# A change to a kernel

A Trainium2 kernel in raw Bass. Each change is traced through the code before it is run; then its result is given, and at the end why.

## The inputs

From the reference program:

~~~python
kernel_name = 'mk_adaln_attn_ffn_d1_seqx_r8_7fe160'
~~~

The reference program's inputs, by name, type and shape:

~~~text
x: float32 [128, 32, 512]
itok_B_0_15: int32 [128]
itok_B_8_3872: int32 [128]
L0_cond_weights: float32 [16, 32, 32]
L0_attn_Wq_c: float32 [192, 512]
L0_attn_bq_c: float32 [192]
L0_attn_Wq_up: float32 [6144, 192]
L0_attn_bq_up: float32 [6144]
L0_attn_Wkv_c: float32 [128, 512]
L0_attn_bkv_c: float32 [128]
L0_attn_Wkv_up: float32 [8192, 64]
L0_attn_bkv_up: float32 [8192]
L0_attn_Wo: float32 [512, 128]
L0_attn_bo: float32 [512]
L0_cond2_log_dt: float32 [32]
L0_cond2_C: float32 [32, 64, 2]
L0_cond2_log_A_real: float32 [32, 64]
L0_cond2_A_imag: float32 [32, 64]
L0_cond2_D: float32 [32]
L0_ffn_qweight: int32 [512, 384]
L0_ffn_weight_scale: float32 [512, 1]
L0_ffn_weight_zero_point: float32 [512, 1]
L0_ffn_bias: float32 [512]
~~~

## The kernel

This version passes the check below. Parts that the changes do not touch are left out, as marked.

~~~python
from contextlib import ExitStack
import math
import concourse.bass as bass
from concourse import mybir
F32 = mybir.dt.float32
F32R = mybir.dt.float32r
I32 = mybir.dt.int32
ALU = mybir.AluOpType
ACT = mybir.ActivationFunctionType
AX = mybir.AxisListType
P = 128
B, C, T = 128, 32, 512
NH = 32
QL, KVL, NOPE, ROPE, VH = 192, 64, 128, 64, 128
QH = NOPE + ROPE
NCOND = 16
NMODE = 64
TT = T // P
QUADS = NH // 4
NPAIR = NH // 2
SCALE = 1.0 / math.sqrt(QH)
HALF = T // 2
SB = 16
ST = SB * C
HT = ST // 2
NS = B // SB
GH = NH // 2
GP = GH // 2
NU = 2 * NS
# ... lines 30 to 52 left out
def exp_begun(dve, chain, x, k, poly):
    chain(dve.tensor_scalar(x, x, -87.0, 88.3, ALU.max, ALU.min))
    chain(dve.tensor_scalar(k, x, LOG2E, MAGIC, ALU.mult, ALU.add))
    chain(dve.tensor_scalar(k, k, MAGIC, None, ALU.subtract))
# ... lines 57 to 72 left out
def reduce_angle(dve, chain, theta, k):
    chain(dve.tensor_scalar(k, theta, INV_2PI, MAGIC, ALU.mult, ALU.add))
    chain(dve.tensor_scalar(k, k, MAGIC, None, ALU.subtract))
# ... lines 76 to 78 left out
    chain(dve.tensor_scalar(k, k, MAGIC, -2 * math.pi, ALU.subtract, ALU.mult))
# ... lines 80 to 83 left out
        self.nc, self.at = nc, -(-nc.sbuf_base // 32) * 32
    def room(self, nbytes):
        at, self.at = self.at, self.at + nbytes
# ... lines 87 to 92 left out
def build(nc, d, out):
    mem = Memory(nc)
    scratch_taps = [nc.dram_tensor(f"taps_scratch{n}", (C, KROW), F32, kind="Internal").ap() for n in range(3)]
    ps = mem.ctx.enter_context(nc.psum_tensor("ps", [P, 8, 512], F32))
# ... lines 97 to 104 left out
    row_stat = t("row_stat", [P, 4, 2 * GP])
# ... lines 106 to 112 left out
    kv = t("kv", [P, ST])
    ctok = t("ctok", [P, 4, KVL])
    KB = 1024
# ... lines 116 to 118 left out
    h_at = m.room(8 * KB)
    wcT_at = m.room(12 * KB)
# ... lines 121 to 128 left out
    ph_at = m.room(8 * KB)
    mix = t("mix", [P, 2, P], at=mix_at)
    x_in = [t(f"x_in{n}", [P, 2, T], at=at) for n, at in enumerate((x_at, h_at + 4 * KB))]
    h_high = t("h_high", [P, 2, TT, HT], F32R, at=qt_at + 16 * KB)
    h_low = t("h_low", [P, 2, TT, HT], F32R, at=qt_at + 24 * KB)
    q_high, q_low = ([t(f"q_{part}{n}", [P, ST], F32R, at=(q_at + (2 * k + n) * 2 * KB if n < 2 else h_at + 2 * k * KB))
                      for n in (0, 2, 1)] for k, part in enumerate(("high", "low")))
    wcT_high = t("wcT_high", [P, TT, 3, P], F32R, at=wcT_at)
    wcT_low = t("wcT_low", [P, TT, 3, P], F32R, at=wcT_at + 6 * KB)
# ... lines 138 to 143 left out
    qt = t("qt", [P, GH, ST], at=qt_at)
    z_high = t("z_high", [P, 4, GP, P], F32R, at=zh_at)
    z_low = t("z_low", [P, 4, GP, P], F32R, at=zl_at)
    pT = t("pT", [P, 4, GH, C], at=ph_at)
    sc = t("sc", [P, 4, GH, C], at=sc_at)
    wq_nope = t("wq_nope", [P, NH, QL + 1], at=zl_at - 128)
    wv = t("wv", [P, NH, KVL], at=ph_at)
# ... lines 151 to 171 left out
        at = small_at[0]
        small_at[0] += -(-4 * math.prod(shape[1:]) // 32) * 32
        assert small_at[0] <= zl_at - 128
        return t(name, shape, dt, at=at)
# ... lines 176 to 184 left out
    theta = o_sum[:, :, 64:128]
    g_t = theta[:, :, 0:LA]
    taps = theta[0:LA, :, 0:LC]
    taps_high = theta[0:LA, :, LC:2 * LC].bitcast(F32R)
# ... lines 189 to 196 stand in the diff
    len_i = t("len_i", [P, B], I32, at=wcT_at + 10 * KB)
    len_f = t("len_f", [P, B], at=wcT_at + 10 * KB + 512)
    zp = t("zp", [P, TT], at=wcT_at + 11 * KB)
    wf = [t(f"wf{n}", [P, T], at=at) for n, at in enumerate((h_at + 4 * KB, h_at + 6 * KB, x_at + 2 * KB, wcT_at))]
    wo_raw = t("wo_raw", [P, TT, VH], at=x_at)
    woT_high = t("woT_high", [VH, T], F32R, at=x_at + 2 * KB)
    less_zr = t("less_zr", [P, TT], at=wcT_at + 11 * KB + 64)
# ... lines 204 to 211 left out
    toep_low = [t(f"toep_low{n}", [P, T], F32R, at=(q_at + 2 * n * KB if n < 4 else h_at + (2 * n - 8) * KB))
                for n in range(R)]
    toep_far = [t(f"toep_far{n}", [P, P], at=at) for n, at in enumerate(
# ... lines 215 to 227 left out
    y_sum = [t(f"y_sum{n}", [B, 1], at=wcT_at + 11 * KB + 128 + 32 * n) for n in range(2)]
# ... lines 229 to 233 left out
    attention_names = ("x_loaded h_ready h_high_done h_low_done q_ready kv_ready "
                       "qca_ready q_high_done q_crossed q_done q_copied kv_done ct_ready ct_done t_ready qt_done s_ready s_taken "
                       "max_done sub_done exp_done sum_done inv_done norm_done turn_done z_ready "
                       "zh_done zl_done out_done part_done o_done o_last qt_last").split()
    taps_names = ("ssm_in step ssm_const zero_ready sin_go sin_done par_ready par_turned parT_done turn_go turn_sin "
                  "decay_go decay_done pool_step gf_ready taps_ready taps_done taps_stored").split()
    ffn_names = "un_ready ffn_in wo_in len_in one_ready row_in wf_ready wfT_ready wfT_done c_done oh_early ol_early woT_ready woT_high_done woT_done".split()
    channel_names = ("bias2_in xb_done oh_done ol_done a_ready x1_done x1b_done b_ready x1T_far_done x1T_high_done x1T_done conv_ready y_done "
                     "yh_done yl_done yl_last f_half res_half f_ready f_scaled sum_taken f_rested res_done").split()
    s = {n: mem.sem(n) for n in weight_names + attention_names + taps_names + ffn_names + channel_names}
    gather_in = [mem.sem(f"gather_in{n}") for n in range(2)]
    ring_x = [mem.sem(f"ring_x{n}") for n in range(RX)]
    ring_toep = [mem.sem(f"ring_toep{n}") for n in range(R)]
# ... lines 247 to 252 stand in the diff
    SBANK = (BS, BS + 1, BX, BT)
    LAT_BANK = (BO, BX) + (BO,) * (QUADS - 2)
    TURN_BANK = (BS,) + (BZ,) * (QUADS - 1)
# ... lines 256 to 275 stand in the diff
    th_of = lambda hs: theta[:, hs, :].rearrange("p h (x c) -> p h x c", x=4)
    def x_arrived(i):
        return s[("x_loaded", "x1_loaded")[i % 2]], 16 * (i // 2 + 1)
    def mix_of(i):
# ... lines 280 to 285 left out
    with nc.Block() as block:
        @block.sync
        def _(sp):
# ... lines 289 to 315 left out
            for k in range(2, NS):
                load_x(2 * k)
                if k == 5:
                    sp.wait_ge(s["taps_done"], 5)
                    for n, part in enumerate((taps_high, taps_low, taps)):
# ... lines 321 to 330 left out
            sp.wait_ge(s["t_ready"], GH * LAST)
# ... lines 332 to 336 left out
            sp.wait_ge(s["t_ready"], GH * NU)
# ... lines 338 to 361 left out
            sp.wait_ge(s["out_done"], NU)
# ... lines 363 to 368 left out
            for n in range(2):
                cols = slice(HALF * (1 - n), HALF * (2 - n))
# ... lines 371 to 375 left out
        def _(pool):
# ... lines 377 to 390 left out
            for b in range(4):
                rows = slice(32 * b, 32 * b + 32)
                pool.memset(set_of[rows, :], float(b)).then_inc(s["delta_ready"], 1)
                pool.tensor_copy(delta[rows, :], ident[rows, rows]).then_inc(s["delta_ready"], 1)
# ... lines 395 to 402 left out
            def mixing(i):
# ... lines 404 to 409 left out
                pool.tensor_tensor(mix_of(i)[:].rearrange("p g (b e) -> p g b e", b=4),
                                   gathered[i % 2][:].unsqueeze(2).broadcast_to([P, 2, 4, C]),
# ... lines 412 to 480 left out
            pool.wait_ge(s["t_ready"], GH * LAST)
# ... lines 482 to 489 left out
            pool.tensor_tensor(o_low[0][:, :, 0:EARLY], o_sum[:, 0:4, 0:EARLY], f(o_high[0][:, :, 0:EARLY]),
                               ALU.subtract).then_inc(s["ol_early"], 1)
# ... lines 492 to 497 left out
            for c in range(C + LAG):
# ... lines 499 to 502 left out
                if 0 <= c - 2 < C - 1:
# ... lines 504 to 507 left out
                    pool.tensor_tensor(y_low[q][:], y[q][:], f(y_high[q][:]), ALU.subtract).then_inc(s["yl_done"], 1)
# ... lines 509 to 511 left out
        def _(pe):
# ... lines 513 to 516 left out
            def mixed_x(i):
                pe.wait_ge(*x_arrived(i))
                pe.wait_ge(s["mix_ready"], i + 1)
                if i >= 2 and i % 2 == 0:
                    pe.wait_ge(s["zl_done"], 8 * (i - 2) + 7)
                elif i >= 2:
                    pe.wait_ge(s["s_taken"], 4 * (i - 2) + 2)
# ... lines 524 to 533 left out
            def project_ca(k):
                if k == 0:
                    pe.wait_ge(s["wcT_done"], 2)
                for tt in range(TT):
                    if tt % 2 == 0:
                        pe.wait_ge(s["h_low_done"], 4 * k + 3 + tt // 2)
                    mm = three(ps[:, BZ + 1, :], wcT_high[:, tt, 1, :], wcT_low[:, tt, 1, :], h_high[:, :, tt, :],
                               h_low[:, :, tt, :], tt == 0, tt == TT - 1)
                mm.then_inc(s["qca_ready"], 1)
            def project_ab(k):
                if k >= 1:
                    pe.wait_ge(s["s_taken"], 4 * (2 * k - 1) + 3)
                for tt in range(TT):
                    mm = three(ps[:, BX, :], wcT_high[:, tt, 0, :], wcT_low[:, tt, 0, :], h_high[:, :, tt, :],
                               h_low[:, :, tt, :], tt == 0, tt == TT - 1)
                mm.then_inc(s["q_ready"], 1)
            def project_kv(k):
                if k == 0:
                    pe.wait_ge(s["wcT_done"], 3)
                for tt in range(TT):
                    mm = three(ps[:, BZ, :], wcT_high[:, tt, 2, :], wcT_low[:, tt, 2, :], h_high[:, :, tt, :],
                               h_low[:, :, tt, :], tt == 0, tt == TT - 1)
                mm.then_inc(s["kv_ready"], 1)
            def turn_latent(k):
# ... lines 558 to 560 left out
                else:
                    pe.wait_ge(s["zl_done"], 16 * k)
                for g in range(4):
                    mm = pe.transpose(ps[:, BZ + 1, 64 * g:64 * g + 64], kv[0:64, g * P:(g + 1) * P], ident[0:64, 0:64])
# ... lines 565 to 587 left out
            def turned_weights(g):
# ... lines 589 to 596 left out
                for p in range(2):
                    for k, src in enumerate((lat[g % 2][:, p, :], wq_rope[:, 2 * g + p, :])):
                        for c in range(3):
                            for e in range(2):
                                rows, part = slice(64 * e, 64 * e + 64), (c + e) % 3
                                mm = pe.matmul(ps[rows, TURN_BANK[g] + p, c * P + 64 * k:c * P + 64 * k + 64],
                                               src[rows, 64 * part:64 * part + 64], ident[rows, rows], start=True,
                                               stop=True)
                mm.then_inc(s["fold_ready"], 1)
            def values_weights(n):
# ... lines 607 to 612 left out
                for p in range(4 * n, 4 * n + 4):
                    mm = pe.transpose(ps[:, BX, (p % 4) * P:(p % 4 + 1) * P],
                                      wv[:, 2 * p:2 * p + 2, :].rearrange("v h c -> v (h c)"), ident[:])
                mm.then_inc(s["wvT_ready"], 1)
            def turned_par():
# ... lines 618 to 620 left out
                for n in range(4):
                    mm = pe.transpose(ps[:, BO, n * C:(n + 1) * C], par[:, n, :], ident[0:C, 0:C])
                mm.then_inc(s["par_turned"], 1)
            def fold(u, j0, j1):
                k, g = u // 2, u % 2
                if j0 == 0:
                    pe.wait_ge(s["q_high_done"], 2 * k + 2)
                    if u >= 2:
                        pe.wait_ge(s["zl_done"], 8 * (u - 1))
                    if u >= 1:
                        pe.wait_ge(s["s_taken"], 4 * u)
                def both(j, weights, moving, c, start=False, stop=False):
                    for e in range(2):
                        rows = slice(64 * e, 64 * e + 64)
                        mm = pe.matmul(ps[:, fold_bank(u, j) + e, :], weights[rows, (GH * g + j) // 2, c, :],
                                       moving[c][rows, :], start=start, stop=stop)
                        if stop:
                            mm.then_inc(s["t_ready"], 1)
                def by_high(j):
                    if j >= 4:
# ... lines 641 to 650 stand in the diff
                        both(j, m_high, q_high, c, start=(c == 0))
                        both(j, m_low, q_high, c)
                def by_low(j):
                    if g == 0 and j == 0:
                        pe.wait_ge(s["q_done"], 2 * k + 2)
                    both(j, m_high, q_low, 0)
                    both(j, m_high, q_low, 2)
                    if g == 0 and j == 0:
                        pe.wait_ge(s["q_copied"], 2 * k + 2)
                    both(j, m_high, q_low, 1, stop=True)
                for j in range(j0, j1, 2):
                    by_high(j)
                    by_low(j)
            def scores(u, n):
                pe.wait_ge(s["qt_done"], qt_count(u + 1, 0))
# ... lines 666 to 669 left out
                if n == 2:
                    if u == 0:
                        pe.wait_ge(s["wvT_done"], 4)
                    else:
                        pe.wait_ge(s["zl_done"], 8 * (u - 1) + 3)
                if n == 3 and u >= 1:
                    pe.wait_ge(s["zl_done"], 8 * (u - 1) + 5)
                for b in range(4):
# ... lines 678 to 691 stand in the diff
                    pe.wait_ge(s["turn_done"], turned(n))
                    for b in range(4):
                        rows = slice(32 * b, 32 * b + 32)
                        for e in range(2):
                            mm = pe.matmul(ps[64 * e:64 * e + 64, z_bank(u, m_, b), P * n:P * n + P], ctok[rows, n, :],
                                           probs(rows, n, e), start=True, stop=True)
                mm.then_inc(s["z_ready"], 1)
            def values(u, m_):
                v = u + 1
                if m_ == 0:
                    pe.wait_ge(s["ct_done"], u // 2 + 1)
                    pe.wait_ge(s["kv_done"], min(NS, v // 2 + 1))
                    pe.wait_ge(s["q_done"], 2 * min(NS, v // 2 + 1))
                    if u == 0:
                        pe.wait_ge(s["parT_done"], 1)
                        pe.wait_ge(s["wvT_done"], 4)
                        pe.wait_ge(s["fold_done"], QUADS)
                    else:
                        pe.wait_ge(s["part_done"], u)
# ... lines 711 to 734 stand in the diff
                    pe.wait_ge(s["zl_done"], 8 * u + 2 * n + 4)
                for a in (2 * n, 2 * n + 1):
                    p = GP * g + a
                    mm = three(ps[:, BO, :], wvT_high[:, p, :], wvT_low[:, p, :], z_high[:, :, a, :], z_low[:, :, a, :],
                               a == 0, a == GP - 1 and u < LAST - 1)
                if n == 3:
                    mm.then_inc(s["out_done"], 1)
            def output_last_high():
                pe.wait_ge(s["zl_done"], 8 * LAST + 4)
                for a in range(4):
                    three(ps[:, BO, :], wvT_high[:, GP + a, :], wvT_low[:, GP + a, :], z_high[:, :, a, :], z_low[:, :, a, :],
                          False, False)
            def output_last_low(half):
                pe.wait_ge(s["zl_done"], 8 * LAST + 4 + 2 * half + 2)
                part = lambda tile, a: tile[:, :, a, 64 * half:64 * half + 64]
                for a in range(4, GP):
                    mm = three(ps[:, BO, :].rearrange("p (n c) -> p n c", n=4)[:, :, 64 * half:64 * half + 64],
                               wvT_high[:, GP + a, :], wvT_low[:, GP + a, :], part(z_high, a), part(z_low, a),
                               False, half == 1 and a == GP - 1)
                if half == 1:
                    mm.then_inc(s["out_done"], 1)
            def tap_products(n):
                pe.wait_ge(s["gf_ready"], 1)
                if n == 0:
                    pe.wait_ge(s["zl_done"], 64)
                else:
                    pe.wait_ge(s["s_taken"], 4 * 8 + 3)
# ... lines 762 to 765 left out
            def turned_ffn(k):
                pe.wait_ge(s["wf_ready"], TT)
                if k == 0:
                    pe.wait_ge(s["zl_done"], 8 * (LAST - 1))
                if k == 1:
                    pe.wait_ge(s["s_taken"], 4 * (LAST - 1) + 3)
                if k == 2:
                    pe.wait_ge(s["ct_done"], NS)
                if k == 3:
                    pe.wait_ge(s["wfT_done"], 2)
                for n in range(TT):
                    mm = pe.transpose(ps[:, FFN_BANK[k], n * P:(n + 1) * P], wf[n][:, k * P:(k + 1) * P], ident[:])
# ... lines 778 to 784 stand in the diff
            def first_mixing(i):
                for g in (2 * i, 2 * i + 1):
                    pe.wait_ge(s["chooser_ready"], g + 1)
                    for k in range(4):
# ... lines 789 to 792 left out
            for _ in range(BUSY):
                pe.matmul(ps[:, BO, :], busy[:, 0:P], busy[:], start=True, stop=True)
# ... lines 795 to 798 left out
            for m_ in range(3):
                for t_ in range(TT):
                    mm = pe.transpose(ps[:, BS + m_, t_ * P:(t_ + 1) * P], wc_raw[:, m_, t_ * P:(t_ + 1) * P], ident[:])
# ... lines 802 to 807 left out
            pe.transpose(ps[:, BO, 0:NH], bq_raw[:, 0:NOPE], ident[0:NH, 0:NH])
            pe.matmul(ps[64:P, BO, 64:64 + NH], bq_raw[:, NOPE:QH], ident[0:NH, 0:NH], start=True, stop=True)
            pe.matmul(ps[:, BO, 100:101], bkv_raw[:, NOPE:NOPE + VH], ones[:], start=True,
# ... lines 811 to 820 left out
            for g in range(4):
                fold(0, 4 * g, 4 * g + 4)
# ... lines 823 to 829 left out
            for u in range(1, LAST):
                if u == 1:
                    for j in range(2):
                        fold(u, 4 * j, 4 * j + 4)
                        turned_weights(6 + j)
                    turned_par()
                    fold(u, 8, 16)
                    values(0, 0)
                    scores(1, 0)
                    scores(1, 1)
                    values(0, 1)
                    scores(1, 2)
                    scores(1, 3)
                else:
                    fold(u, 0, 14)
                    values(u - 1, 0)
                    fold(u, 14, 16)
                    values(u - 1, 1)
                    for n in range(4):
                        scores(u, n)
                output(u - 1, 0)
                i = u + 1
                if u % 2 == 1 and i < 2 * NS:
                    mixed_x(i)
                    mixed_x(i + 1)
                    output(u - 1, 1)
                    output(u - 1, 2)
# ... lines 857 to 859 left out
                    output(u - 1, 3)
                else:
                    output(u - 1, 1)
# ... lines 863 to 867 left out
                    output(u - 1, 2)
                    if u == LAST - 1:
                        turned_ffn(1)
                    output(u - 1, 3)
                    if u == LAST - 1:
                        turned_ffn(2)
# ... lines 874 to 894 stand in the diff
                output_last_low(half)
            def attention_out(c):
                q, g, j = c % 2, (c // 4) % 2, c % 4
                pe.wait_ge(s["ol_done"], c // 4 + 1)
                if c < 4:
                    pe.wait_ge(s["ol_early"], 1)
                if c == 0:
                    pe.wait_ge(s["woT_done"], 1)
                    pe.wait_ge(s["zl_done"], 8 * NU)
# ... lines 904 to 908 left out
                pe.matmul(a, o_low[g][:, j, :], woT_high[:], start=False, stop=True).then_inc(s["a_ready"], 1)
            def turned(c):
                q = c % 2
                pe.wait_ge(s["x1_done"], c + 1)
# ... lines 913 to 919 stand in the diff
            def convolved(c):
                q = c % 2
                pe.wait_ge(s["x1T_done"], c + 1)
                pe.wait_ge(s["x1T_far_done"], c + 1)
# ... lines 924 to 926 left out
                for e in range(TT - 1):
                    rows = slice(e * P, (e + 1) * P)
                    high, low = (tile[q][:, 0:TT - e, :].rearrange("p t b -> p (t b)") for tile in (x1T_high, x1T_low))
                    three(ps[:, 4 + q, e * P:T], toep_high[c % R][:, rows], toep_low[c % R][:, rows], high, low, e == 0, False)
# ... lines 931 to 949 left out
            def projected_last():
# ... lines 951 to 953 left out
                for n, (weights, width) in enumerate(((wfT_b, HALF + 2), (wfT_a, HALF))):
# ... lines 955 to 970 left out
        def _(act):
# ... lines 972 to 985 left out
            def projected_ca(k):
# ... lines 987 to 989 left out
                act.activation(q_high[2][:], ps[:, BZ + 1, :], ACT.Identity,
# ... lines 991 to 993 left out
            def projected_ab(k):
                act.wait_ge(s["q_ready"], k + 1)
                act.activation(q_high[0][:], ps[:, BX, :], ACT.Identity,
# ... lines 997 to 999 left out
            def projected_kv(k):
                act.wait_ge(s["kv_ready"], k + 1)
                act.activation(kv[:], ps[:, BZ, :], ACT.Identity, bias=bkv_c[:, 0:1]).then_inc(s["kv_done"], 1)
            def latent(k):
                act.wait_ge(s["ct_ready"], k + 1)
                act.copy(ctok[:].rearrange("p g c -> p (g c)"), ps[:, BZ + 1, 0:4 * KVL]).then_inc(s["ct_done"], 1)
# ... lines 1006 to 1019 left out
            def decay_exp(c):
                act.wait_ge(s["decay_go"], c + 1)
                act.activation(turns, turns, ACT.Exp).then_inc(s["decay_done"], 1)
            def fold(u, j0, j1):
                if u == 0 and j0 == 0:
                    act.wait_ge(s["wcT_ready"], 3)
                    act.wait_ge(s["taps_stored"], 48)
                    act.wait_ge(s["bias_done"], 2)
                for j in range(j0, j1):
                    h = GH * (u % 2) + j
                    if j in BY_DVE and 1 <= u < LAST:
                        continue
                    if u < 2 and j % 4 == 0:
                        act.wait_ge(s["mb_done"], 2 * (h // 4) + 2)
                    act.wait_ge(s["t_ready"], GH * u + j + 1)
                    act.activation(qt[:, j, :], ps[:, fold_bank(u, j) + j % 2, :], ACT.Identity,
                                   bias=m_bias[:, h:h + 1]).then_inc(s["qt_done"], 1)
# ... lines 1037 to 1046 stand in the diff
                    act.wait_ge(s["fold_ready"], QUADS)
                    act.wait_ge(s["h_ready"], 4)
                    act.wait_ge(s["par_turned"], 1)
                for b in range(b0, b1):
                    act.copy(z_part(z_high, m_, b), z_made(u, m_, b)).then_inc(s["zh_done"], 1)
            def part_taken(u):
# ... lines 1053 to 1056 left out
                if u % 2 == 0:
                    act.activation(tile, ps[:, BO, :], ACT.Identity, bias=bv_sum[:, 0:1]).then_inc(s["part_done"], 1)
                else:
                    act.copy(tile, ps[:, BO, :]).then_inc(s["part_done"], 1)
            def output(n):
                first = SB * (NS - 1) + 8 * n
                act.activation(o_sum[:, :, first:first + 8].rearrange("p c b -> p b c"),
                               ps[:, BO, n * HT:(n + 1) * HT].rearrange("p (b c) -> p b c", b=8), ACT.Identity,
                               bias=bv_sum[:, 0:1]).then_inc(s["o_last"], 1)
            def ffn_high(k):
                act.wait_ge(s["wfT_ready"], k + 1)
                if k == 0:
                    act.wait_ge(s["t_ready"], GH * LAST)
                act.copy(wfT_a[:, k, :], ps[:, FFN_BANK[k], 0:HALF]).then_inc(s["wfT_done"], 1)
                act.copy(wfT_b[:, k, 0:HALF], ps[:, FFN_BANK[k], HALF:T]).then_inc(s["wfT_done"], 1)
# ... lines 1072 to 1075 left out
            def wo_high():
                act.wait_ge(s["woT_ready"], 1)
                act.copy(woT_high[:], ps[:, BX, :]).then_inc(s["woT_high_done"], 1)
            act.wait_ge(s["const_ready"], 2)
            act.copy(warm[:], ones[:])
            for m_ in range(3):
                act.wait_ge(s["wcT_ready"], m_ + 1)
                act.copy(wcT_high[:, :, m_, :],
                         ps[:, BS + m_, :].rearrange("p (t n) -> p t n", t=TT)).then_inc(s["wcT_high_done"], 1)
# ... lines 1085 to 1094 left out
            for g in range(4):
                fold(0, 4 * g, 4 * g + 4)
# ... lines 1097 to 1099 left out
                act.copy(wvT_high[:, 4 * g:4 * g + 4, :].rearrange("p a n -> p (a n)"),
                         ps[:, BX, :]).then_inc(s["wvT_high_done"], 1)
                if g == 0:
                    act.wait_ge(s["sin_go"], 1)
                    act.activation(sin1[:], ang[:], ACT.Sin).then_inc(s["sin_done"], 1)
                    act.activation(sin2[:], ang[:], ACT.Sin, scale=0.5).then_inc(s["sin_done"], 1)
                    act.activation(warm[:], ones[:], ACT.Exp)
            lat_taken(7)
            latent(0)
            for n in range(2):
                fold(1, 4 * n, 4 * n + 2)
                soft(0, 2 * n)
                fold(1, 4 * n + 2, 4 * n + 4)
                soft(0, 2 * n + 1)
                weights_high(6 + n)
            fold(1, 8, 10)
            act.wait_ge(s["par_turned"], 1)
            act.copy(parT[:].rearrange("p a h -> p (a h)"), ps[:, BO, 0:4 * C]).then_inc(s["parT_done"], 1)
            fold(1, 10, 16)
            for u in range(1, LAST):
                if u >= 2:
                    fold(u, 0, 2)
                    if u % 2 == 0:
                        soft(u - 1, 3)
                    fold(u, 2, 4)
                    part_taken(u - 2)
                    fold(u, 4, 6)
                    if u == 8:
                        decay_exp(1)
                    fold(u, 6, 10)
                    if u == 8:
                        decay_exp(2)
                    fold(u, 10, 12)
# ... lines 1133 to 1135 left out
                    fold(u, 12, 14)
                    if u == LAST - 1:
                        ffn_float(2)
                    values(u - 1, 0, 0, 3)
                    fold(u, 14, 16)
                    values(u - 1, 0, 3, 4)
# ... lines 1142 to 1145 left out
                else:
                    values(0, 0, 0, 4)
                values(u - 1, 1, 0, 4)
# ... lines 1149 to 1165 left out
                else:
                    for n in range(4):
                        soft(u, n)
                        if u == LAST - 1:
# ... lines 1170 to 1191 stand in the diff
            act.activation(o_high[0][:, :, EARLY:].rearrange("p c b -> p b c"),
                           ps[:, BO, :].rearrange("p (b c) -> p b c", b=SB)[:, :, 0:4], ACT.Identity,
                           bias=bv_sum[:, 0:1]).then_inc(s["oh_done"], 1)
            act.wait_ge(s["ol_done"], 1)
            output(0)
            output(1)
# ... lines 1198 to 1220 left out
        def _(dve):
            rows = lambda n: flat(sc[:, n]).rearrange("p (r c) -> p r c", c=C)
            stat = lambda n: row_stat[:, n, :]
            wide = lambda n: stat(n).unsqueeze(2).broadcast_to([P, 2 * GP, C])
# ... lines 1225 to 1229 left out
            def mixed_low(i):
                for n in range(2):
                    dve.wait_ge(s["h_high_done"], 2 * i + n + 1)
                    dve.tensor_tensor(h_low[:, i % 2, 2 * n:2 * n + 2, :].rearrange("p a n -> p (a n)"),
                                      ps[:, MIX_BANK(i, n), :],
                                      f(h_high[:, i % 2, 2 * n:2 * n + 2, :].rearrange("p a n -> p (a n)")),
                                      ALU.subtract).then_inc(s["h_low_done"], 1)
            def projected_ca(k):
                dve.wait_ge(s["q_high_done"], 2 * k + 1)
                dve.scalar_tensor_tensor(out=q_low[2][:], in0=ps[:, BZ + 1, :], scalar=bq_c[:, 1:2], in1=f(q_high[2][:]),
                                         op0=ALU.add, op1=ALU.subtract).then_inc(s["q_done"], 1)
                dve.wait_ge(s["q_done"], 2 * k + 1)
                dve.tensor_copy(q_low[1][64:P, :], f(q_low[2][0:64, :])).then_inc(s["q_copied"], 1)
            def projected_ab(k):
                dve.wait_ge(s["q_high_done"], 2 * k + 2)
                dve.scalar_tensor_tensor(out=q_low[0][:], in0=ps[:, BX, :], scalar=bq_c[:, 0:1], in1=f(q_high[0][:]),
                                         op0=ALU.add, op1=ALU.subtract).then_inc(s["q_done"], 1)
                dve.wait_ge(s["q_done"], 2 * k + 2)
                dve.tensor_copy(q_low[1][0:64, :], f(q_low[0][64:P, :])).then_inc(s["q_copied"], 1)
            def weights_low(g):
                dve.wait_ge(s["fold_high"], g + 1)
                pair = lambda tile: tile[:, 2 * g:2 * g + 2].rearrange("p a c n -> p a (c n)")
                dve.tensor_tensor(pair(m_low), ps[:, TURN_BANK[g]:TURN_BANK[g] + 2, 0:3 * P], f(pair(m_high)),
                                  ALU.subtract).then_inc(s["fold_done"], 1)
            def take_scores(u, n):
                dve.wait_ge(s["s_ready"], 4 * u + n + 1)
                dve.transpose(flat(sc[:, n]), ps[:, SBANK[n], :]).then_inc(s["s_taken"], 1)
            def below_max(u, n):
                dve.wait_ge(s["s_taken"], 4 * u + n + 1)
                dve.tensor_reduce(stat(n), rows(n), AX.X, ALU.max).then_inc(s["max_done"], 1)
                dve.wait_ge(s["max_done"], 4 * u + n + 1)
                dve.tensor_tensor(rows(n), rows(n), wide(n), ALU.subtract).then_inc(s["sub_done"], 1)
            def normalised(u, n):
                dve.wait_ge(s["exp_done"], 4 * u + n + 1)
                dve.tensor_reduce(stat(n), rows(n), AX.X, ALU.add).then_inc(s["sum_done"], 1)
                dve.wait_ge(s["sum_done"], 4 * u + n + 1)
                dve.reciprocal(stat(n), stat(n)).then_inc(s["inv_done"], 1)
                dve.wait_ge(s["inv_done"], 4 * u + n + 1)
                dve.tensor_tensor(rows(n), rows(n), wide(n), ALU.mult).then_inc(s["norm_done"], 1)
                dve.wait_ge(s["norm_done"], 4 * u + n + 1)
                dve.transpose(flat(pT[:, n]), flat(sc[:, n])).then_inc(s["turn_done"], 1)
            def values(u, m_, b0, b1):
                for b in range(b0, b1):
                    dve.wait_ge(s["zh_done"], 8 * u + 4 * m_ + b + 1)
                    dve.tensor_tensor(z_part(z_low, m_, b), z_made(u, m_, b), f(z_part(z_high, m_, b)),
                                      ALU.subtract).then_inc(s["zl_done"], 1)
            def late_head(u, j):
                h = GH * (u % 2) + j
                dve.wait_ge(s["t_ready"], GH * u + j + 1)
                dve.tensor_scalar(qt[:, j, :], ps[:, fold_bank(u, j) + j % 2, :], m_bias[:, h:h + 1], None,
                                  ALU.add).then_inc(s["qt_last"], 1)
            def angle_step(c, k):
                hs = slice(HC * c, HC * c + HC)
# ... lines 1283 to 1290 left out
                if k == 3:
                    chain(dve.tensor_scalar(tu, tu, MAGIC, None, ALU.subtract))
# ... lines 1293 to 1300 left out
                if k == 9:
                    chain(dve.tensor_scalar(tu, tu, MAGIC, -2 * math.pi, ALU.subtract, ALU.mult))
# ... lines 1303 to 1315 left out
            def values_low(n):
                dve.wait_ge(s["wvT_high_done"], n + 1)
                dve.tensor_tensor(wvT_low[:, 4 * n:4 * n + 4, :].rearrange("p a n -> p (a n)"), ps[:, BX, :],
                                  f(wvT_high[:, 4 * n:4 * n + 4, :].rearrange("p a n -> p (a n)")),
                                  ALU.subtract).then_inc(s["wvT_done"], 1)
# ... lines 1321 to 1356 left out
            for m_ in range(2):
                dve.wait_ge(s["wcT_high_done"], m_ + 1)
                dve.tensor_tensor(wcT_low[:, :, m_, :], ps[:, BS + m_, :].rearrange("p (t n) -> p t n", t=TT),
                                  f(wcT_high[:, :, m_, :]), ALU.subtract).then_inc(s["wcT_done"], 1)
# ... lines 1361 to 1363 left out
            dve.tensor_tensor(wcT_low[:, :, 2, :], ps[:, BS + 2, :].rearrange("p (t n) -> p t n", t=TT),
                              f(wcT_high[:, :, 2, :]), ALU.subtract).then_inc(s["wcT_done"], 1)
            dve.wait_ge(s["bias_ready"], 1)
            dve.tensor_copy(wq_nope[:, :, QL], ps[:, BO, 0:NH]).then_inc(s["bq_copied"], 1)
            dve.tensor_copy(m_bias[64:P, :], ps[64:P, BO, 64:64 + NH]).then_inc(s["bias_done"], 1)
            dve.tensor_copy(bv_sum[:], ps[:, BO, 100:101]).then_inc(s["bias_done"], 1)
# ... lines 1370 to 1403 left out
            chain(dve.reciprocal(kk[:], t1[:]))
            chain(dve.tensor_tensor(t1[:], w_im[:], a_imag[:], ALU.mult))
            chain(dve.tensor_tensor(t2[:], w_re[:], ea, ALU.mult))
            chain(dve.tensor_tensor(t1[:], t1[:], t2[:], ALU.subtract))
# ... lines 1408 to 1417 left out
            chain(dve.tensor_tensor(w_re[:], t1[:], t2[:], ALU.subtract))
# ... lines 1419 to 1439 left out
            for u in range(1, LAST):
# ... lines 1441 to 1448 left out
                if u == LAST - 1:
# ... lines 1450 to 1452 left out
                    chain(dve.tensor_scalar(less_zr[:], less_zr[:], MAGIC, -1.0, ALU.subtract, ALU.mult))
# ... lines 1454 to 1462 left out
                late_head(u, GH - 3)
                if u == 1:
                    late_head(u, GH - 1)
                    values(0, 0, 0, 4)
                else:
                    values(u - 1, 0, 0, 2)
                    late_head(u, GH - 1)
                    values(u - 1, 0, 2, 4)
                values(u - 1, 1, 0, 4)
# ... lines 1472 to 1497 left out
                if u == 8:
                    taps_taken(1)
                    dve.wait_ge(s["taps_done"], 2)
                    dve.tensor_tensor(taps[0:1, :, 0], taps[0:1, :, 0], d_row[:], ALU.add).then_inc(s["taps_done"], 1)
                    dve.wait_ge(s["taps_done"], 3)
# ... lines 1503 to 1556 stand in the diff
            for k in range(TT):
                chain(dve.tensor_scalar(mask[:, k, :], len_f[:], l_pos[:, 0:1], float(P * k), ALU.subtract, ALU.is_gt))
            dve.wait_ge(s["oh_done"], 1)
            dve.scalar_tensor_tensor(out=o_low[0][:, :, EARLY:].rearrange("p c b -> p b c"),
                                     in0=ps[:, BO, :].rearrange("p (b c) -> p b c", b=SB)[:, :, 0:4],
                                     scalar=bv_sum[:, 0:1],
                                     in1=f(o_high[0][:, :, EARLY:]).rearrange("p c b -> p b c"), op0=ALU.add,
                                     op1=ALU.subtract).then_inc(s["ol_done"], 1)
            dve.wait_ge(s["c_done"], 1)
            def split(g):
                dve.wait_ge(s["oh_done"], g + 1)
                dve.tensor_tensor(o_low[g % 2][:], o_sum[:, 4 * g:4 * g + 4, :], f(o_high[g % 2][:]),
                                  ALU.subtract).then_inc(s["ol_done"], 1)
            for c in range(C + LAG):
# ... lines 1571 to 1581 left out
                if 0 <= c - 2 < C:
# ... lines 1583 to 1588 left out
                    if c - 2 == C - 1:
                        dve.wait_ge(s["yh_done"], C)
                        dve.wait_ge(s["f_ready"], C - 2)
                        dve.tensor_tensor(y_low[q][:], y[q][:], f(y_high[q][:]), ALU.subtract).then_inc(s["yl_last"], 1)
                if 0 <= c - 1 < C:
# ... lines 1594 to 1597 left out
                    dve.tensor_tensor(x1T_low[q][:].rearrange("p t b -> p (t b)"), ps[:, 2 + q, :],
                                      f(x1T_high[q][:]).rearrange("p t b -> p (t b)"),
                                      ALU.subtract).then_inc(s["x1T_done"], 1)
# ... lines 1601 to 1623 left out
            for n in range(2):
                cols = slice(HALF * (1 - n), HALF * (2 - n))
# ... lines 1626 to 1652 left out
~~~

## The check

Each version is built for the chip and then run in the instruction-level simulator with its race detector on. The run must end, and the outputs must be finite and agree with the reference within bounds. A version can fail by a data race, a semaphore race, a deadlock, NaN or inf, wrong values, a read of memory that it has not written, or a refusal by the build. The simulator fills memory that was never written with NaN and refuses most reads of bytes that still belong to an earlier tile.

## Change 1, to the kernel above

~~~diff
--- before.py
+++ after.py
@@ -189,8 +189,9 @@
     taps_low = theta[32:32 + LA, :, 0:LC].bitcast(F32R)
     turns = o_sum[:, :, 48:64].rearrange("p (h x) c -> p h x c", x=4)
     R, RX = 6, 10
-    sc_last = t("sc_last", [P, 4, 2, GH // 2, C], at=wcT_at)
-    pT_last = [t(f"pT_last{n}", [P, 4, GH // 2, C], at=at) for n, at in enumerate((h_at + 4 * KB, ph_at))]
+    sc_last = t("sc_last", [P, 4, 4 * (GH // 4), C], at=wcT_at)
+    pT_last = [t(f"pT_last{n}", [P, 4, GH // 4, C], at=at + 2 * KB * (n % 2)) for n, at in
+               enumerate((h_at + 4 * KB, h_at + 4 * KB, ph_at, ph_at))]
     qw = t("qw", [P, TT, 3 * P], I32, at=wcT_at)
     un = [t(f"un{n}", [P, P, 4], I32, at=wcT_at + (6 + 2 * n) * KB) for n in range(2)]
     mask = t("mask", [P, TT, B], at=wcT_at + 8 * KB)
@@ -247,6 +248,7 @@
     stored = [mem.sem(f"stored{n}") for n in range(3)]
     BT, BS, BZ, BO, BX = 0, 2, 4, 6, 7
     ZBANK = ((BZ, BZ + 1, BX, BO), (BT, BT + 1, BZ, BZ + 1))
+    LATE_ZBANK = ((BX, BZ, BZ + 1, BO), (BZ, BZ + 1, BT, BS))
     LAST_ZBANK = ((BT, BT + 1, BS, BS + 1), (BZ, BZ + 1, BX, BT))
     FOLD_BANK = (BT, BS)
     CHOSEN_BANK = (BZ + 1, BX)
@@ -256,20 +258,19 @@
     MIX_BANK = lambda i, e: (BS + e if i % 2 else BT + e if i == 0 else (BT + 1, BZ)[e])
     TAP_BANK = (BZ, BX)
     FFN_BANK = (BZ, BX, BZ + 1, BZ)
-    LAST_SBANK = ((BS, BS + 1), (BZ, BZ + 1))
+    LAST_SBANK = (BX, BZ, BX, BT + 1)
     LAST = NU - 1
     LAG = 3
     BUSY = 4
     BY_DVE = (GH - 3, GH - 1)
     qt_count = lambda u, j: GH * u + j - 2 * max(0, min(u, LAST) - 1) - (sum(h < j for h in BY_DVE) if 1 <= u < LAST else 0)
-    z_bank = lambda u, m_, b: (LAST_ZBANK if u == LAST else ZBANK)[m_][b]
+    z_bank = lambda u, m_, b: (LAST_ZBANK if u == LAST else LATE_ZBANK if u == LAST - 1 else ZBANK)[m_][b]
     z_part = lambda tile, m_, b: tile[:, :, 4 * m_:4 * m_ + 4, 32 * b:32 * b + 32]
     z_made = lambda u, m_, b: ps[:, z_bank(u, m_, b), :].rearrange("p (n a c) -> p n a c", n=4, c=C)
-    fold_bank = lambda u, j: FOLD_BANK[(j // 2 + (u == LAST and j >= GH // 2)) % 2]
+    fold_bank = lambda u, j: FOLD_BANK[j // 2 % 2]
     f_bank = lambda c: 6 if c < C - 2 else 2 if c == C - 2 else 0
     flat = lambda ap: ap.rearrange("p a n -> p (a n)")
-    pT_two = lambda h, m_: pT_last[h][:, 2 * m_:2 * m_ + 2].rearrange("p n a c -> p n (a c)")
-    two_of = lambda tile, u, m_: tile[:, 2 * m_:2 * m_ + 2, u - LAST].rearrange("p n a c -> p n (a c)")
+    q_flat = lambda q: sc_last[:, q].rearrange("p a c -> p (a c)")
     EARLY = B - SB
     by_h = lambda n, hs: parT[:, n, hs].unsqueeze(2).unsqueeze(3).broadcast_to([P, HC, 4, LA])
     by_l = lambda tile: tile[:].rearrange("p (x c) -> p x c", x=4).unsqueeze(1).broadcast_to([P, HC, 4, LA])
@@ -641,10 +642,6 @@
                         pe.wait_ge(s["qt_done"], qt_count(u, j - 2))
                     if u < 2 and j % 4 == 0:
                         pe.wait_ge(s["fold_done"], (GH * g + j) // 4 + 1)
-                    if u == LAST and j == GH // 2:
-                        pe.wait_ge(s["s_taken"], 4 * LAST + 4)
-                    if u == LAST and j == GH // 2 + 2:
-                        pe.wait_ge(s["zl_done"], 8 * (LAST - 1) + 6)
                     for c in (0, 2, 1):
                         if c == 1 and g == 0 and j == 0:
                             pe.wait_ge(s["q_crossed"], 2 * k + 2)
@@ -678,14 +675,18 @@
                     tok = slice((4 * n + b) * C, (4 * n + b + 1) * C)
                     mm = pe.matmul(ps[32 * b:32 * b + 32, SBANK[n], :], kv[:, tok], qt[:, :, tok], start=True, stop=True)
                 mm.then_inc(s["s_ready"], 1)
-            def scores_half(h, n):
-                pe.wait_ge(s["qt_done"], qt_count(LAST, 8 * h + 8))
-                if n == 0 and h == 1:
-                    pe.wait_ge(s["zl_done"], 8 * LAST)
-                for b in range(4):
-                    tok = slice((4 * n + b) * C, (4 * n + b + 1) * C)
-                    mm = pe.matmul(ps[32 * b:32 * b + 32, LAST_SBANK[h][n // 2], 256 * (n % 2):256 * (n % 2) + 256], kv[:, tok],
-                                   qt[:, 8 * h:8 * h + 8, tok], start=True, stop=True)
+            def scores_last(q):
+                pe.wait_ge(s["qt_done"], qt_count(LAST, 4 * q + 4))
+                if q == 0:
+                    pe.wait_ge(s["wfT_done"], 2 * TT)
+                    pe.wait_ge(s["s_taken"], 4 * LAST)
+                if q == 2:
+                    pe.wait_ge(s["zl_done"], 8 * (LAST - 1) + 1)
+                for n in range(4):
+                    for b in range(4):
+                        tok = slice((4 * n + b) * C, (4 * n + b + 1) * C)
+                        mm = pe.matmul(ps[32 * b:32 * b + 32, LAST_SBANK[q], P * n:P * n + P], kv[:, tok],
+                                       qt[:, 4 * q:4 * q + 4, tok], start=True, stop=True)
                 mm.then_inc(s["s_ready"], 1)
             def value_block(u, m_, turned, probs):
                 for n in range(4):
@@ -711,24 +712,34 @@
                     if u == 8:
                         pe.wait_ge(s["taps_done"], 2)
                     if u == LAST - 1:
-                        pe.wait_ge(s["wfT_done"], 2 * TT)
+                        pe.wait_ge(s["s_taken"], 4 * LAST + 2)
                 else:
                     if v == LAST:
-                        pe.wait_ge(s["qt_done"], qt_count(LAST, 6))
+                        pe.wait_ge(s["qt_done"], qt_count(LAST, GH - 1))
+                        pe.wait_ge(s["zl_done"], 8 * u + 3)
                     else:
                         pe.wait_ge(s["qt_done"], qt_count(v, GH - 2))
                         pe.wait_ge(s["qt_last"], 2 * v - 1)
-                    pe.wait_ge(s["zl_done"], 8 * u + 2)
+                        pe.wait_ge(s["zl_done"], 8 * u + 2)
                 value_block(u, m_, lambda n: 4 * u + n + 1, lambda rows, n, e: pT[rows, n, 8 * m_ + e:8 * m_ + 8:2, :])
             def values_last(h):
                 if h == 0:
                     pe.wait_ge(s["qt_done"], qt_count(NU, 0))
+                    pe.wait_ge(s["zl_done"], 8 * LAST)
+                    pe.wait_ge(s["s_taken"], 4 * NU)
                 else:
-                    pe.wait_ge(s["s_taken"], 4 * NU + 4)
                     pe.wait_ge(s["woT_done"], 1)
                     pe.wait_ge(s["zl_done"], 8 * LAST + 1)
-                value_block(LAST, h, lambda n: 4 * LAST + 4 * h + 2 * (n // 2) + 2,
-                            lambda rows, n, e: pT_last[h][rows, n, e:8:2, :])
+                for q in (2 * h, 2 * h + 1):
+                    pe.wait_ge(s["turn_done"], 4 * LAST + q + 1)
+                    for n in range(4):
+                        for b in range(4):
+                            rows = slice(32 * b, 32 * b + 32)
+                            for e in range(2):
+                                o = P * n + 64 * (q % 2)
+                                mm = pe.matmul(ps[64 * e:64 * e + 64, z_bank(LAST, h, b), o:o + 64], ctok[rows, n, :],
+                                               pT_last[q][rows, n, e:4:2, :], start=True, stop=True)
+                mm.then_inc(s["z_ready"], 1)
             def output(u, n):
                 g = u % 2
                 if n % 2 == 0:
@@ -778,7 +789,7 @@
                 mm.then_inc(s["wfT_ready"], 1)
             def turned_wo():
                 pe.wait_ge(s["wo_in"], 16)
-                pe.wait_ge(s["zl_done"], 8 * LAST)
+                pe.wait_ge(s["s_taken"], 4 * LAST + 3)
                 for n in range(TT):
                     mm = pe.transpose(ps[:, BX, n * P:(n + 1) * P], wo_raw[:, n, :], ident[:])
                 mm.then_inc(s["woT_ready"], 1)
@@ -874,21 +885,23 @@
                         turned_ffn(3)
                     if u == 8:
                         tap_products(1)
-            fold(LAST, 0, 8)
+            fold(LAST, 0, 6)
+            scores_last(0)
+            fold(LAST, 6, 10)
+            scores_last(1)
+            fold(LAST, 10, 12)
             values(LAST - 1, 0)
-            for n in range(4):
-                scores_half(0, n)
+            fold(LAST, 12, 14)
+            scores_last(2)
+            fold(LAST, 14, 16)
             values(LAST - 1, 1)
-            fold(LAST, 8, 12)
+            scores_last(3)
+            output(LAST - 1, 0)
+            output(LAST - 1, 1)
             turned_wo()
-            fold(LAST, 12, 16)
-            output(LAST - 1, 0)
-            for n in range(4):
-                scores_half(1, n)
-            output(LAST - 1, 1)
-            values_last(0)
             output(LAST - 1, 2)
             output(LAST - 1, 3)
+            values_last(0)
             output_last_high()
             values_last(1)
             for half in range(2):
@@ -913,7 +926,7 @@
                 if c >= 2:
                     pe.wait_ge(s["x1T_done"], c - 1)
                 else:
-                    pe.wait_ge(s["s_taken"], 4 * NU + 4)
+                    pe.wait_ge(s["s_taken"], 4 * NU)
                 for t_ in range(TT):
                     mm = pe.transpose(ps[:, 2 + q, t_ * P:(t_ + 1) * P], x1[q][:, t_ * P:(t_ + 1) * P], ident[:])
                 mm.then_inc(s["b_ready"], 1)
@@ -1037,10 +1050,9 @@
             def soft(u, n):
                 act.wait_ge(s["sub_done"], 4 * u + n + 1)
                 act.activation(flat(sc[:, n]), flat(sc[:, n]), ACT.Exp, scale=SCALE).then_inc(s["exp_done"], 1)
-            def soft_two(u, m_):
-                act.wait_ge(s["sub_done"], 4 * u + 2 * m_ + 2)
-                act.activation(two_of(sc_last, u, m_), two_of(sc_last, u, m_), ACT.Exp,
-                               scale=SCALE).then_inc(s["exp_done"], 2)
+            def soft_last(q):
+                act.wait_ge(s["sub_done"], 4 * LAST + q + 1)
+                act.activation(q_flat(q), q_flat(q), ACT.Exp, scale=SCALE).then_inc(s["exp_done"], 1)
             def values(u, m_, b0, b1):
                 act.wait_ge(s["z_ready"], 2 * u + m_ + 1)
                 if u == 0 and m_ == 0 and b0 == 0:
@@ -1170,22 +1182,20 @@
                             ffn_high(n)
             fold(LAST, 0, 4)
             part_taken(LAST - 2)
-            fold(LAST, 4, 8)
+            fold(LAST, 4, 10)
+            soft_last(0)
+            soft_last(1)
+            fold(LAST, 10, 12)
             values(LAST - 1, 0, 0, 4)
-            values(LAST - 1, 1, 0, 4)
-            fold(LAST, 8, 10)
-            soft_two(LAST, 0)
-            fold(LAST, 10, 12)
-            soft_two(LAST, 1)
+            fold(LAST, 12, 16)
+            values(LAST - 1, 1, 0, 2)
+            soft_last(2)
+            values(LAST - 1, 1, 2, 4)
             wo_high()
-            fold(LAST, 12, 16)
-            values(LAST, 0, 0, 1)
-            soft_two(NU, 0)
-            values(LAST, 0, 1, 3)
-            soft_two(NU, 1)
-            values(LAST, 0, 3, 4)
+            soft_last(3)
+            values(LAST, 0, 0, 4)
             act.wait_ge(s["o_done"], NS - 1)
-            act.wait_ge(s["s_ready"], 4 * NU + 4)
+            act.wait_ge(s["s_ready"], 4 * NU)
             act.copy(o_high[0][:, :, 0:EARLY], o_sum[:, 0:4, 0:EARLY]).then_inc(s["oh_early"], 1)
             values(LAST, 1, 0, 4)
             act.wait_ge(s["out_done"], NU)
@@ -1503,54 +1513,43 @@
                     dve.tensor_copy(taps_high, taps).then_inc(s["taps_done"], 1)
                     dve.wait_ge(s["taps_done"], 4)
                     dve.tensor_tensor(taps_low, taps, f(taps_high), ALU.subtract).then_inc(s["taps_done"], 1)
-            def two_rows(u, m_):
-                return sc_last[:, 2 * m_:2 * m_ + 2, u - LAST]
-            def two_stat(u, m_):
-                return row_stat[:, 2 * m_:2 * m_ + 2, GP * (u - LAST):GP * (u - LAST + 1)]
-            def two_wide(u, m_):
-                return two_stat(u, m_).unsqueeze(3).broadcast_to([P, 2, GP, C])
-            def take_two(u, m_):
-                dve.wait_ge(s["s_ready"], 4 * u + 4)
-                dve.transpose(two_of(sc_last, u, m_), ps[:, LAST_SBANK[u - LAST][m_], :].rearrange("p (n x) -> p n x", n=2)
-                              ).then_inc(s["s_taken"], 2)
-            def below_two(u, m_):
-                n = 4 * u + 2 * m_ + 2
+            last_rows = lambda q: sc_last[:, q]
+            last_stat = lambda q: row_stat[:, q, :]
+            last_wide = lambda q: last_stat(q).unsqueeze(2).broadcast_to([P, 4 * (GH // 4), C])
+            def begun_last(q):
+                n = 4 * LAST + q + 1
+                dve.wait_ge(s["s_ready"], n)
+                dve.transpose(q_flat(q), ps[:, LAST_SBANK[q], :]).then_inc(s["s_taken"], 1)
                 dve.wait_ge(s["s_taken"], n)
-                dve.tensor_reduce(two_stat(u, m_), two_rows(u, m_), AX.X, ALU.max).then_inc(s["max_done"], 2)
+                dve.tensor_reduce(last_stat(q), last_rows(q), AX.X, ALU.max).then_inc(s["max_done"], 1)
                 dve.wait_ge(s["max_done"], n)
-                dve.tensor_tensor(two_rows(u, m_), two_rows(u, m_), two_wide(u, m_), ALU.subtract).then_inc(s["sub_done"], 2)
-            def normalised_two(u, m_):
-                n = 4 * u + 2 * m_ + 2
+                dve.tensor_tensor(last_rows(q), last_rows(q), last_wide(q), ALU.subtract).then_inc(s["sub_done"], 1)
+            def ended_last(q):
+                n = 4 * LAST + q + 1
                 dve.wait_ge(s["exp_done"], n)
-                dve.tensor_reduce(two_stat(u, m_), two_rows(u, m_), AX.X, ALU.add).then_inc(s["sum_done"], 2)
+                dve.tensor_reduce(last_stat(q), last_rows(q), AX.X, ALU.add).then_inc(s["sum_done"], 1)
                 dve.wait_ge(s["sum_done"], n)
-                dve.reciprocal(two_stat(u, m_), two_stat(u, m_)).then_inc(s["inv_done"], 2)
+                dve.reciprocal(last_stat(q), last_stat(q)).then_inc(s["inv_done"], 1)
                 dve.wait_ge(s["inv_done"], n)
-                dve.tensor_tensor(two_rows(u, m_), two_rows(u, m_), two_wide(u, m_), ALU.mult).then_inc(s["norm_done"], 2)
+                dve.tensor_tensor(last_rows(q), last_rows(q), last_wide(q), ALU.mult).then_inc(s["norm_done"], 1)
                 dve.wait_ge(s["norm_done"], n)
-                if u == LAST and m_ == 0:
+                if q == 0:
                     dve.wait_ge(s["wfT_ready"], TT)
-                dve.transpose(pT_two(u - LAST, m_), two_of(sc_last, u, m_)).then_inc(s["turn_done"], 2)
-            values(LAST - 1, 0, 0, 2)
-            take_two(LAST, 0)
-            take_two(LAST, 1)
-            values(LAST - 1, 0, 2, 4)
-            values(LAST - 1, 1, 0, 2)
-            below_two(LAST, 0)
-            values(LAST - 1, 1, 2, 4)
-            below_two(LAST, 1)
-            normalised_two(LAST, 0)
-            normalised_two(LAST, 1)
+                dve.transpose(pT_last[q][:].rearrange("p n a c -> p (n a c)"), q_flat(q)).then_inc(s["turn_done"], 1)
+            begun_last(0)
+            begun_last(1)
+            ended_last(0)
+            values(LAST - 1, 0, 0, 4)
+            ended_last(1)
+            begun_last(2)
+            values(LAST - 1, 1, 0, 4)
+            begun_last(3)
             dve.wait_ge(s["woT_high_done"], 1)
             dve.wait_ge(s["t_ready"], GH * NU)
             dve.tensor_tensor(woT_low[:], ps[:, BX, :], f(woT_high[:]), ALU.subtract).then_inc(s["woT_done"], 1)
-            for m_ in range(2):
-                take_two(NU, m_)
-            for m_ in range(2):
-                below_two(NU, m_)
+            ended_last(2)
             values(LAST, 0, 0, 4)
-            for m_ in range(2):
-                normalised_two(NU, m_)
+            ended_last(3)
             values(LAST, 1, 0, 4)
             dve.wait_ge(s["len_in"], 16)
             chain(dve.tensor_copy(len_f[:], len_i[:]))
~~~

### Trace

1. The diff, in order.
   - `sc_last` becomes [P,4,16,C] at `wcT_at`. `pT_last` becomes four 2 KiB tiles.
   - `LATE_ZBANK` is added for u=14, `LAST_SBANK` becomes (7,4,7,1), and `z_bank`, `fold_bank` and `q_flat` change.
   - Two waits leave PE `fold`. `scores_half` becomes `scores_last(q)`.
   - The waits in `values` and `values_last` change, and `turned_wo` waits `s_taken` 63.
   - The PE tail is reordered, and `turned` waits 4*NU.
   - ACT gets `soft_last` and a new tail order. DVE gets `begun_last` and `ended_last` and a new tail order.

2. Sizes. The constants are GH=16, LAST=15, NU=16, P=128. `sc_last` holds 4*16*32*4 = 8 KiB, the same as before. Each `pT_last` holds 4*4*32*4 = 2 KiB. They sit at `h_at`+4K, `h_at`+6K, `ph_at` and `ph_at`+2K, inside the old two 4 KiB ranges. There is no growth.

3. Index mapping.
   - `scores_last(q)` writes rows 32b and columns 128n..128n+127 from four heads: 4*32 = 128 columns, filling 512 over four n.
   - The 32x32 transpose gives rows (n,a) with the keys innermost. `last_rows(q)` is [P,16,32], and `row_stat[:, q, :]` has 2*GP = 16 entries. The broadcast matches.
   - The second transpose yields (n,a,c), read as `pT_last[q][rows, n, e:4:2, :]`, 2*32 = 64 columns.
   - The output column is `o = P*n + 64*(q%2)`. `z_made` expects (n, a of 4, c), and q odd holds pairs 2 and 3, offset 64. The mapping agrees for q=0, 1 and 3.

4. Could `start=True` on the second q spoil the first q's columns of one bank? The Trainium skill's PSUM page states that `first_mm` clears bits and not data, and nothing here accumulates across those writes. The first columns survive.

5. PSUM in the PE tail, fold first. Pair 0 uses banks 0,1, pair 2 banks 2,3, pair 4 banks 0,1, and so on. `fold(15,0)` waits `zl_done` 112 and `s_taken` 60, so unit 14's scores are taken. Each j>=4 waits `qt_count(u, j-2)`: pair 12 needs head 9 evicted, pair 14 needs head 11. The special `fold_bank` is gone and the alternation is uniform; the two removed waits guarded nothing that remains, since no score quarter and no `values(14,1)` block is written to banks 0 to 3 before the last fold.

6. Scores 0 to bank 7: FFN banks are 4,7,5,4, and `wfT_done` 8 covers them. Score bank 7 of unit 14 is covered by `s_taken` 60. Scores 1 to bank 4 follow on the same queue after the same waits.

7. `values(14,0)` writes 7,4,5,6. `s_taken` 4*15+2 = 62 covers 7 and 4. Bank 6 needs output 13 taken, and `part_done` 14 gives that. The moved `wfT_done` wait is still ahead, in `scores_last(0)`, which covers bank 5.

8. Scores 2 go to bank 7 again, waiting `zl_done` 113. `LATE_ZBANK[0][0]` is 7, and the DVE subtraction of b=0 follows ACT's copy through `zh_done`, so both readers are finished.

9. `values(14,1)` writes 4,5,0,2. `zl_done` 8*14+3 = 115 frees 7,4,5. `qt_count(15,15)` means heads 0..14 are evicted: bank 0 held head 12 and bank 2 head 14. Head 15 is in bank 3, untouched. Scores 3 go to bank 1 (head 13), waiting for all 16 heads. No collision appears.

10. `output(14,0)` writes bank 6 while b=3 may be unread? `if n % 2 == 0` leads to a wait for 8*14+4 = 116, all four reads of m0. Then `turned_wo` into bank 7 waits `s_taken` 63, meaning scores 2 are taken.

11. `values_last(0)` writes 0,1,2,3. `zl_done` 120 frees 0 and 2, `s_taken` 64 frees 1, and the full `qt_done` frees 3. `values_last(1)` writes 4,5,7,0: `woT_done` frees 7, 121 frees 0, and 120 was already waited for 4 and 5. Bank 6 keeps accumulating; neither call enters it.

12. Could the three queues deadlock?
    - ACT evicts heads 0..9 while PE needs only 4 for scores 0 and 8 for scores 1. DVE `begun_last(0)` and `begun_last(1)` then feed `soft_last(0)` and `soft_last(1)`.
    - ACT evicts 10 and 11 and copies m0. DVE needs exp 61, then those copies, then exp 62: all are earlier on ACT.
    - PE scores 2 need 12 heads and `zl_done` 113, both reached. ACT `fold(LAST, 12, 16)` needs PE pair 14, which needs 12 heads.
    - ACT copies m1 b0,b1, then `soft_last(2)` needs `begun_last(2)`, placed before DVE's m1 subtractions.
    - Scores 3, outputs and `turned_wo` feed `wo_high`, then `woT_low`. `soft_last(3)` needs `begun_last(3)`, which precedes DVE's wait on `woT_high_done`.
    - PE `output(14,2)` needs 120, and DVE has passed it. `values_last(0)` needs turns 61 and 62, done. `values_last(1)` needs 63 and 64. DVE's 64 waits for its `values(LAST,0)`, which needs ACT copies and `z_ready` 31, issued before. The printed cycle is open.

13. SBUF reuse.
    - `sc_last` q=0 overlies `wf[3]` at `wcT_at`. `begun_last(0)` waits `s_ready` 61, after every `turned_ffn` on PE, whose matmuls complete in order per the Trainium skill's TensorE page.
    - `pT_last[0]` overlies `wf[0]`, and `wfT_ready` TT is kept; q=1 follows on the same engine.
    - `pT_last[2]` overlies unit 14's `pT`. `ended_last(2)` comes after DVE's `values(14,1)`, which depended on `z_ready` 30, so the reads are over.
    - `z_high` for unit 15 waits `z_ready` 31, now behind all of `output(14, n)`.

14. Same-engine DVE dependencies: `begun_last` waits `s_taken`, then `max_done`. `ended_last` waits exp, sum, inv and norm, each with n = 61..64. Every increment is now 1, one per q, so the counts end at 64. `s_ready`, `s_taken` and `turn_done` formerly ended at 68. The printed waits in `turned`, in `values_last` and before `oh_early` are lowered to 64.

15. What does `t_ready` 256 imply now? It comes before `turned_wo` and `values(14,1)`, where previously it came after them. `woT_low` separately waits `woT_high_done`. The SP loads behind `sp.wait_ge(s["t_ready"], GH * NU)` have left-out targets. Printed `toep_low` places are `q_at` and `h_at`..+4K, whose q readers are the folds, so 256 still covers those. Targets such as `toep_far` are not printed, and no verdict can rest on them.

16. Later phase: `turned(c)` writes banks 2 and 3 that `values_last(0)` used. `attention_out(0)` waits `zl_done` 128 on PE, and x1 depends on attention. The lower `s_taken` count adds no exposure.

17. Weighing: no printed access is left unordered and no count is unreachable. The riskiest new access is `values(14,1)` into banks 0 and 2 right behind the folds, closed by `qt_count(LAST, GH - 1)` and `zl_done` 8*u+3. The remaining doubt is the weaker meaning of `t_ready` 256 for unprinted loads, and any unprinted wait above 64. The forecast is a pass.

Verdict before the run: it passes the check (chance of passing: 77 in 100).

### Result

The version passed the check. It also gave the right result on a Trainium2 chip.

## Why change 1 passed

A near version failed with a data race:

~~~text
PsumBankConflict: PSUM bank conflict (core 0): PE WRITE(ps) and the earlier DVE READ(ps) both use PSUM bank 1, partitions 0-31, and nothing orders them: the earlier instruction is DVE instruction #849 and engine PE is only synchronized with DVE instructions through #848.
Prior Instruction I-10993 : DVE StreamTranspose wait:S[s_ready]>=64 out=[dt.float32@sc_last_133_set+1536:[[2048, 128], [1, 512]]] in=[dt.float32@ps_set+512:[[4096, 128], [1, 512]]]  update:S[s_taken]++1
[cut]
~~~

From that version to this one:

~~~diff
--- before.py
+++ after.py
@@ -727,6 +727,6 @@
                     pe.wait_ge(s["qt_done"], qt_count(NU, 0))
                     pe.wait_ge(s["zl_done"], 8 * LAST)
+                    pe.wait_ge(s["s_taken"], 4 * NU)
                 else:
-                    pe.wait_ge(s["s_taken"], 4 * NU)
                     pe.wait_ge(s["woT_done"], 1)
                     pe.wait_ge(s["zl_done"], 8 * LAST + 1)
~~~

The tightest spot is the final unit's first value block. `LAST_SBANK = (BX, BZ, BX, BT + 1)` puts the last score quarter in bank 1. `LAST_ZBANK[0]` is banks 0, 1, 2, 3, so `values_last(0)` writes bank 1 with b=1.

DVE runs `values(LAST - 1, 1, 0, 4)`, raising `zl_done` to 120, and then `begun_last(3)`, whose first instruction transposes bank 1. `pe.wait_ge(s["zl_done"], 8 * LAST)` therefore stops one DVE instruction short of that read. `turn_done` 61 and 62 come earlier still, and `qt_done` reports ACT's evictions. Only `pe.wait_ge(s["s_taken"], 4 * NU)`, value 64, covers the transpose.

The near version had that wait only in the `else` branch, which `values_last(1)` reaches after `values_last(0)` has written bank 1. Its message names the transpose: `wait:S[s_ready]>=64`, input `ps_set+512` (bank 1), `S[s_taken]++1`. PE is synchronized through #848, likely the subtraction that brings `zl_done` to 120, and the reader is #849.

The deciding rule is in the message and on the Trainium skill's PSUM page: two engines on one bank and quadrant must be ordered. The count comes from the code.

The trace in hindsight. The forecast was right. Step 11 decided it: "`s_taken` 64 frees 1" is the exact protection that the near version lacked. Step 17 ranked `values(14,1)` as the riskiest access; its cited waits, `qt_done` 227 and `zl_done` 115, do hold, but the near failure lay in `values_last(0)`. Steps 15 and 17 left a doubt resting on left-out lines, namely the loads behind `t_ready` 256 and any wait above 64. The pass with the race detector on settles it for the simulator; the chip run gave the right result, which shows no harm in that run. Step 12's finding of no deadlock is confirmed by the completed run.

To carry over. When score tiles move to a PSUM bank that a later matmul block overwrites, find the last reader in its engine's order and check that a semaphore wait before the first overwrite reaches that very instruction; a wait one instruction earlier, or in a later block, does not cover it.
